# A change to a kernel

A Trainium2 kernel in raw Bass. Each change is traced through the code before it is run; then its result is given, and at the end why.

## The inputs

From the reference program:

~~~python
kernel_name = 'mk_gps_d1_gnn_r32_4b149e'
~~~

The reference program's inputs, by name, type and shape:

~~~text
x: float32 [3125, 256]
src: int32 [53125]
dst: int32 [53125]
edge_type_400: int32 [53125]
L0_gnn_rel1: float32 [400, 256]
L0_gnn_W_in1: float32 [256, 256]
L0_gnn_W_out1: float32 [256, 256]
L0_gnn_W_loop1: float32 [256, 256]
L0_gnn_b1: float32 [256]
L0_gnn_rel2: float32 [400, 256]
L0_gnn_W_in2: float32 [256, 256]
L0_gnn_W_out2: float32 [256, 256]
L0_gnn_W_loop2: float32 [256, 256]
L0_gnn_b2: float32 [256]
L0_gnn_res: float32 [1]
L0_gnn_mu_w: float32 [256, 256]
L0_gnn_mu_b: float32 [256]
L0_mix_Wq: float32 [4, 256, 256]
L0_mix_Wk: float32 [4, 256, 256]
L0_mix_Wv: float32 [4, 256, 256]
L0_mix_Wo: float32 [4, 256, 256]
L0_mix_bo: float32 [4, 256]
L0_mix_ln1_g: float32 [4, 256]
L0_mix_ln1_b: float32 [4, 256]
L0_mix_W1: float32 [4, 256, 1024]
L0_mix_b1: float32 [4, 1024]
L0_mix_W2: float32 [4, 1024, 256]
L0_mix_b2: float32 [4, 256]
L0_mix_ln2_g: float32 [4, 256]
L0_mix_ln2_b: float32 [4, 256]
L0_ffn_sW1: float32 [256, 256]
L0_ffn_sb1: float32 [256]
L0_ffn_sW2: float32 [256, 128]
L0_ffn_sb2: float32 [128]
L0_ffn_sW3: float32 [128, 256]
L0_ffn_sb3: float32 [256]
L0_ffn_eW1: float32 [4, 256, 128]
L0_ffn_eb1: float32 [4, 128]
L0_ffn_eW2: float32 [4, 128, 64]
L0_ffn_eb2: float32 [4, 64]
L0_ffn_eW3: float32 [4, 64, 256]
L0_ffn_eb3: float32 [4, 256]
L0_ffn_gW: float32 [256, 4]
L0_ffn_gb: float32 [4]
~~~

## The kernel

This version passes the check below. Parts that the changes do not touch are left out, as marked.

~~~python
from contextlib import ExitStack
import numpy as np
import concourse.bass as bass
from concourse import mybir
F32 = mybir.dt.float32
I32 = mybir.dt.int32
ALU = mybir.AluOpType
ACT = mybir.ActivationFunctionType
AX = mybir.AxisListType.X
ds = bass.ds
P = 128
D = 256
KC = D // P
T = 125
EP = P
GT = 5
# ... lines 17 to 21 left out
RING = 8
SLOTS = 4
UNIT = 2
WIN = 8
BLOCK = 4
CUT = 112
# ... lines 28 to 32 left out
def build(nc, io, out):
    N = io["x"].shape[0]
    E = io["src"].shape[0]
    L, _, FF = io["L0_mix_W1"].shape
    FC = FF // P
    NT = N // T
    NG = NT // GT
# ... lines 40 to 43 left out
    GL = 2
# ... lines 45 to 49 left out
        for gi in range(NG):
# ... lines 51 to 55 left out
    RU, UW, BU = RING // UNIT, WIN // UNIT, BLOCK // UNIT
    UNITS, WINS = STEPS2 // UNIT, STEPS2 // WIN
    assert all(n % UNIT == 0 for n in STEPS_FRONT + STEPS_JOINT + sum(STEPS_GROUP, ())) and RING == WIN
    SCH = STEPS // 2
# ... lines 60 to 63 left out
    NX = io["L0_ffn_eW1"].shape[0]
    EH2 = io["L0_ffn_eW2"].shape[2]
    SCALE = float(DH) ** -0.25
    AW = D + 1
    PD_INDICES, PD_ROWS, PD_FALLS, PD_KEYS = 3, 10, 25, 46
    EARLY = 15
    PAIR_ROWS = max(r for r in range(1, P + 1) if (E - 1) % r == 0)
# ... lines 71 to 77 stand in the diff
    rel2_d = nc.dram_tensor("second_relation_rows", [STEPS2 // BLOCK, P, BLOCK * D], F32, kind="Internal").ap()
    def group_rows(t, gi):
        return t[ds(gi * (GT * T), GT * T), :].rearrange("(j p) d -> p j d", p=T)
    with ExitStack() as ctx:
        def sb(name, shape, dt=F32):
            return ctx.enter_context(nc.sbuf_tensor(name, shape, dt))
        def sem(name):
            return ctx.enter_context(nc.semaphore(name))
        def bank(name):
            return ctx.enter_context(nc.psum_tensor(name, [P, 512], F32))
        ps_seg = [bank("ps_seg0"), bank("ps_seg1")]
        ps_hid = [bank("ps_hid0"), bank("ps_hid1")]
# ... lines 90 to 94 left out
        ps_two, ps_turn = [ps_dn, ps_kv], [ps_x1, ps_x2]
        xres = sb("xres", [T, NT, D])
        qT_all = sb("qT_all", [P, NT, KC * T])
        accp = sb("acc", [P, 2 * NT, AW])
        acc = accp[0:T]
# ... lines 100 to 107 left out
        bo_b = sb("bo_b", [T, D])
# ... lines 109 to 125 left out
        xh = sb("xh", [T, GT, D])
        hT = sb("hT", [P, GT, KC, T])
        gT = sb("gT", [P, 2, FC, T])
# ... lines 129 to 134 left out
        qrow = sb("qrow", [T, GT, D])
# ... lines 136 to 146 left out
        stat = sb("stat", [T, GT, 6])
        mv = sb("mv", [T, GT, 2])
        var = sb("var", [T, GT])
        seed = sb("seed", [T, GT], I32)
        rstd = sb("rstd", [T, GT])
        tmp = sb("tmp", [T, GT])
# ... lines 153 to 184 left out
        first, tile_of, base, place, bad = (scratch(SCH, 4) for _ in range(5))
# ... lines 186 to 211 left out
        hT_all = qT_all
        gone = last_buf(NT)
        lg, gate, gex = (last_buf(NT, NX) for _ in range(3))
        beat, beat2 = (last_buf(NT, NX, NX) for _ in range(2))
        assert last_at[0] <= 2 * NT * AW
        sb1p, sb2p, eb1p = b1p[:, 0:KC], b1p[:, KC:KC + 1], b1p[:, KC + 1:KC + 1 + NX]
        eb2p = ln2p[0:EH2].rearrange("p m c -> p (m c)")
        gateb = sb("gateb", [T, NX])
        START = {}
        def counted(name, start=0):
            s = sem(name)
            START[id(s)] = start
            return s
# ... lines 225 to 241 left out
        s_r2st = [counted(f"second_relations_stored{h}", 16) for h in range(RING // BLOCK)]
        s_r2ld = [sem(f"second_relations_loaded{b}") for b in range(2 * RING // BLOCK)]
        s_claim = sem("slot_claimed")
        s_msg = counted("messages_ready", RU + 1)
        s_seg = counted("segments_done", RU)
        s_acc = counted("acc_added", 3)
# ... lines 248 to 253 left out
        s_gadd = counted("general_added", 1)
# ... lines 255 to 260 left out
        s_xr = sem("x_ready")
        s_ln = sem("norm_dve")
        s_xha = sem("front_xh_ready")
        s_tra = counted("front_xh_transposed", 2)
        s_hTa = counted("front_hT_ready", 1)
        s_kv = sem("kv_done")
        s_kve = counted("kv_copied", 1)
        s_q = counted("q_done", 2)
        s_qe = counted("q_copied", 1)
# ... lines 270 to 276 left out
        s_ctx = counted("context_done", 1)
        s_cacc = counted("context_added", 1)
# ... lines 279 to 282 left out
        s_qtr = counted("q_transposed", 1)
        s_qTe = counted("qT_copied", 1)
# ... lines 285 to 289 left out
        s_ao = counted("attention_done", 1)
        s_xa = counted("x_attention_added", 1)
        s_xh = sem("xh_ready")
        s_tr = counted("xh_transposed", GT)
        s_hT = counted("hT_ready", 1)
        s_b2 = sem("ffn_bias_added")
        s_up = sem("hidden_done")
        s_gel = counted("gelu_done", 2)
        s_fo = counted("ffn_done", 1)
        s_xf = counted("x_ffn_added", 1)
# ... lines 300 to 302 left out
        s_sc = sem("sums_scaled")
        s_dtr = counted("dense_transposed", SLOTS)
        s_dT = counted("dense_T_ready", 1)
        s_dy = counted("dense_product_done", 2)
        s_db = counted("dense_biased", 2)
        s_dt = sem("dense_tanh")
# ... lines 309 to 328 stand in the diff
        s_e1 = sem("last_hidden1_done")
        s_e1a = counted("last_hidden1_ready", 1)
        s_e2 = sem("last_hidden2_done")
        s_e2a = counted("last_hidden2_ready", 1)
        s_eo = counted("experts_done", 1)
        s_ez = counted("row_combined", 1)
        block = ctx.enter_context(nc.Block())
        class Chain:
            def __init__(self, eng, s, base=0):
                self.eng, self.s, self.base, self.n = eng, s, base, 0
            def __call__(self, ins):
                ins.then_inc(self.s, 1)
                self.n += 1
            def wait(self):
                self.eng.wait_ge(self.s, self.base + self.n)
        def hold(eng, s, value):
            eng.wait_ge(s, value)
            eng.sem_inc(s_claim, 1)
        def inv_sqrt(dve, chain, variance, v, bits, y, t, between=lambda: None):
            chain(dve.tensor_scalar(v, variance, EPS, None, ALU.add))
            chain.wait()
            chain(dve.tensor_scalar(bits, v.bitcast(I32), 1, None, ALU.arith_shift_right))
            chain.wait()
            chain(dve.tensor_scalar(y.bitcast(I32), bits, -1.0, RSQRT_SEED, ALU.mult, ALU.add))
            for newton in range(3):
                if newton == 1:
                    between()
                chain.wait()
                chain(dve.scalar_tensor_tensor(t, y, -0.5, v, ALU.mult, ALU.mult))
                chain.wait()
                chain(dve.tensor_tensor(t, t, y, ALU.mult))
                chain.wait()
                chain(dve.scalar_tensor_tensor(y, t, 1.5, y, ALU.add, ALU.mult))
        def norm_stats(dve, chain, rows, between=lambda: None):
# ... lines 363 to 372 left out
        INV_STEPS = 3 + 9
        NORM_STEPS = 2 * GT + INV_STEPS
# ... lines 375 to 386 left out
        def transpose_rows(pe, dst, rows):
            for c in range(KC):
                ins = pe.transpose(dst[:, c * T:(c + 1) * T], rows[:, c * P:(c + 1) * P], ident[0:T, 0:T])
            return ins
        def pair(j):
            return j // 2 * 2, min(j // 2 * 2 + 2, GT)
        def columns(v):
            return v.rearrange("(c p) -> p c", p=P)
        MOVED = 2 * 16
        def rows_of(w):
            return w.rearrange("(c p) n -> p c n", p=P)
# ... lines 398 to 403 stand in the diff
                for j in range(1, AHEAD + 1):
                    tile(it * AHEAD + j, j, False, False)
            for t in range((NT - 2) // AHEAD * AHEAD + 1, NT):
                tile(t, t, False, t)
# ... lines 408 to 411 left out
        def marks(lay, gi):
            n = STEPS_GROUP[lay][gi] // UNIT
            if lay < L - 1:
# ... lines 415 to 440 left out
        mu_w, sW1, sW2, gW = (last_w(n, KC) for n in ("mu", "sW1", "sW2", "gW"))
# ... lines 442 to 445 left out
        def x_rows(gi):
            return xres[:, ds(gi * GT, GT), :]
        def x_row(t):
            return xres[:, ds(t, 1), :].rearrange("p o d -> p (o d)")
        def over_rows(b):
            return b[:, :].unsqueeze(1).broadcast_to([T, GT, D])
        def e2T_of(e):
            return e2T[:, e // 2, e % 2, :]
        def at_tile(b, t):
            return b[:, ds(t, 1), :].rearrange("p o n -> p (o n)")
# ... lines 456 to 461 left out
        def load_ln1(eng, lay):
            eng.dma_start(ln1p[:, 0, :], columns(io["L0_mix_ln1_g"][lay]),
                         allow_slow_non_contiguous=True).then_inc(s_wqkv, 16)
            eng.dma_start(ln1p[:, 1, :], columns(io["L0_mix_ln1_b"][lay]),
                         allow_slow_non_contiguous=True).then_inc(s_wqkv, 16)
# ... lines 467 to 472 left out
        def load_ln2(eng, lay):
            eng.dma_start(ln2p[:, 0, :], columns(io["L0_mix_ln2_g"][lay]),
                         allow_slow_non_contiguous=True).then_inc(s_ln2, 16)
            eng.dma_start(ln2p[:, 1, :], columns(io["L0_mix_ln2_b"][lay]),
                         allow_slow_non_contiguous=True).then_inc(s_ln2, 16)
        def load_b2(eng, lay):
            eng.dma_start(b2_b[:, :], io["L0_mix_b2"][lay].partition_broadcast(T)).then_inc(s_b2l, 16)
        def load_w1(eng, lay):
            eng.dma_start(w1, rows_of(io["L0_mix_W1"][lay])).then_inc(s_w1, 16)
            eng.dma_start(b1p[:, :], columns(io["L0_mix_b1"][lay]),
                         allow_slow_non_contiguous=True).then_inc(s_w1, 16)
# ... lines 484 to 504 left out
        def _(sp):
# ... lines 506 to 539 left out
            sp.dma_start(res_b[:, :], io["L0_gnn_res"].partition_broadcast(T)).then_inc(s_par, 16)
# ... lines 541 to 543 left out
            with sp.Fori(0, STEPS2 // RING) as it:
                for h in range(RING // BLOCK):
                    for u in range(h * BU, (h + 1) * BU):
                        sp.wait_ge(s_edge[u], it * (2 * 16 * UNIT) + 2 * 16 * UNIT)
                    sp.dma_start(rel2_d[ds(it * (RING // BLOCK) + h, 1)].rearrange("o p (s d) -> p (o s) d", d=D),
                                 rg[:, h * BLOCK:(h + 1) * BLOCK, D:]).then_inc(s_r2st[h], 16)
            sp.wait_ge(s_tr, DENSE_LAYER * NT + (DENSE_GROUP + 2) * GT)
            sp.wait_ge(s_qtr, ((DENSE_LAYER + 1) * NG + DENSE_GROUP - 1) * GT + 1)
# ... lines 552 to 554 left out
            for k in range(SLOTS):
                sp.wait_ge(s_h1[k], MOVED * (len(range(k, NT, SLOTS)) + 1))
            with sp.Fori(0, STEPS2 // (2 * RING)) as it:
                for b in range(len(s_r2ld)):
                    sp.wait_ge(s_msg, it * (2 * RU) + (UNITS + RU + 1 + (b + 1) * BU - 2 * RU))
                    sp.dma_start(rg2[:, b * BLOCK:(b + 1) * BLOCK, :].rearrange("p s d -> p (s d)"),
                                 rel2_d[ds(it * len(s_r2ld) + b, 1)].rearrange("o p n -> p (o n)")).then_inc(s_r2ld[b], 16)
            sp.wait_ge(s_tr, (L * NT + GT))
            dense_rows(1)
            for gi in range(NG):
                sp.wait_ge(s_ez, (gi + 1) * GT + 1)
                move(sp, group_rows(out, gi), x_rows(gi), s_out)
            sp.wait_ge(s_out, MOVED * NG)
        @block.gpsimd
        def _(pool):
# ... lines 570 to 579 left out
            pool.iota(iota_i, [[1, T]], base=0, channel_multiplier=0).then_inc(s_ppool, 1)
            pool.wait_ge(s_ppool, 1)
            pool.affine_select(out=ident[:, :], in_=ident[:, :], compare_op=ALU.not_equal, fill=1.0, base=0,
                               pattern=[[-1, P]], channel_multiplier=1)
            pool.affine_select(out=quad_first, in_=quad_first, compare_op=ALU.not_equal, fill=1.0, base=0,
# ... lines 585 to 589 left out
            pool.wait_ge(s_clr, 1)
            load_table(pool, 0, s_src)
            load_table(pool, 2, s_src)
            pool.memset(zeros[:, :], 0.0)
# ... lines 594 to 599 stand in the diff
                if g == 0:
                    pool.wait_ge(s_xn_st, MOVED * len(range(0, NG, 2)))
                    pool.wait_ge(s_xn_st2, MOVED * len(range(1, NG, 2)))
                    pool.wait_ge(s_rel, 32)
                else:
                    for k in range(SLOTS):
                        pool.wait_ge(s_h1[k], MOVED * (len(range(k, NT, SLOTS)) + 1))
                for step in range(STEPS2):
                    k = step % RING
                    if step % UNIT == 0:
                        pool.wait_ge(s_seg, g * UNITS + step // UNIT + 1)
                    pool.indirect_dma_start(
                        xg[:, k, 0:D], None, rows, bass.IndirectOffsetOnAxis(ap=idx_tab[:, step, 0:1], axis=0))\
                        .then_inc(s_edge[k // UNIT], 16)
                    if g == 0:
                        if k % BLOCK == 0:
                            pool.wait_ge(s_r2st[k // BLOCK], step // RING * 16 + 16)
# ... lines 617 to 622 stand in the diff
                        with pool.Fori(0, GHT) as i:
                            n = i + (g * 2 + half) * GHT
                            hold(pool, s_gadd, n * NT + 1)
                            for t, name in ((gsrc, "src"), (gtype, "edge_type_400"), (gdst, "dst")):
                                pool.dma_start(t, io[name][ds(i * T + half * SPLIT * T, T)].rearrange("(p o) -> p o", o=1),
                                               allow_slow_non_contiguous=True).then_inc(s_gidx, 16)
                            hold(pool, s_gidx, n * 48 + 48)
                            pool.indirect_dma_start(
                                xg[0:T, 0, 0:D], None, rows,
# ... lines 632 to 635 left out
                if g == 0:
                    with pool.Fori(0, NT) as t:
                        pool.wait_ge(s_sc, t + 1)
                        pool.tensor_copy(at_tile(acc, t), zeros[:, :])
# ... lines 640 to 671 stand in the diff
            p.wait()
            for hd in range(P // DH):
                dve.memset(head_mask[hd * DH:(hd + 1) * DH, hd * DH:(hd + 1) * DH], 1.0)
            for e in range(1, NX):
# ... lines 676 to 678 left out
            chain = Chain(dve, s_ln)
            for part_of in (range(EARLY), range(EARLY, NT)):
                for t in part_of:
                    if t % GT == 0:
                        dve.wait_ge(s_x[t // GT], MOVED)
# ... lines 684 to 702 left out
            class Edges:
# ... lines 704 to 710 left out
                def add(self, w):
                    dve.wait_ge(s_seg, self.g * UNITS + (UW * (w + 1) + RU))
                    for m in range(2):
                        dve.wait_ge(s_acc, (self.g * WINS + w) * 2 + (m + 3))
                        a = acc[:, ds(self.rows[m], 1), :].rearrange("p o n -> p (o n)")
                        dve.scalar_tensor_tensor(a, ps_seg[w % 2][0:T, 0:AW],
                                                 in_tile[:, ds(w, 1), m], a, ALU.mult, ALU.add).then_inc(s_acc, 1)
# ... lines 718 to 737 left out
                def stage(self, at):
                    base = (at - self.g * STEPS2) // UNIT
# ... lines 740 to 752 left out
            class Front:
# ... lines 754 to 760 left out
                def row(self, j):
                    return x_row(self.ga * GT + j)
                def stats(self, between):
                    hold(dve, s_xr, self.grp + 1)
                    stats_of("a", self.la, self.ga, self.row, between)
# ... lines 766 to 814 left out
            class Feed:
# ... lines 816 to 818 left out
                def row(self, j):
# ... lines 820 to 823 left out
                def stats(self, between, beside=lambda j: None):
                    def rows(j):
                        beside(j)
                        hold(dve, s_xa, self.tn + (j + 2))
                        return self.row(j)
                    stats_of("b", self.lay, self.gi, rows, between)
# ... lines 830 to 901 left out
            def joint(la, upto, one):
# ... lines 903 to 928 left out
                def beside(j):
                    if j + 1 < GT:
                        b.add_attention(j + 1)
# ... lines 932 to 1003 left out
            def general(g):
                hold(dve, s_acc, (g + 1) * (2 * WINS) + 3)
                with dve.If(dve.value_load(unsorted_i[0:1, 0:1], min_val=0, max_val=1) == 1):
                    for half in range(2):
                        dve.tensor_scalar(gedge, part[:, 0:1], float(half * SPLIT * T), None, ALU.add).then_inc(s_gkey, 1)
                        with dve.Fori(0, GHT) as i:
# ... lines 1010 to 1022 left out
                            with dve.Fori(0, NT) as d:
# ... lines 1024 to 1030 left out
                                dve.tensor_tensor(a, a, ps_seg[0][0:T, 0:AW], ALU.add).then_inc(s_gadd, 1)
                    hold(dve, s_gadd, (g + 1) * (GTILES * NT) + 1)
            def dense(g):
# ... lines 1034 to 1048 left out
                def scale(t, j):
                    dve.wait_ge(s_dtr, t + (g * NT + 1))
# ... lines 1051 to 1053 left out
                    ins.then_inc(s_sc, 1)
                def update(t, j):
                    dve.wait_ge(s_dt, t + (g * NT + 1))
                    v = result(t, j)
                    dve.scalar_tensor_tensor(v, v, res_b[:, 0:1], h_rows[j % AHEAD], ALU.mult, ALU.add).then_inc(s_hn, 1)
                def dense_tile(t, j, first, last):
                    if not last or last + 2 < NT:
                        scale(t + 2, j + 2)
                    dve.wait_ge(s_sc, t + (g * NT + 1))
                    dve.wait_ge(s_dy, t + (g * NT + 3))
                    if g == 0:
                        dve.wait_ge(s_h1[j % SLOTS], (MOVED * (t // SLOTS) if isinstance(t, int) else
                                                      (t - j) * (MOVED // SLOTS) + MOVED * (j // SLOTS)) + MOVED)
                    dve.tensor_tensor(result(t, j), ps_two[j % 2][0:T, 0:D], gb_b[:, :], ALU.add).then_inc(s_db, 1)
                    if not first:
# ... lines 1069 to 1079 stand in the diff
            p(dve.tensor_copy(ramp, ramp_i))
            p(dve.tensor_copy(enum, enum_i))
            dve.wait_ge(s_tabl, 16 * 6)
            p(dve.tensor_copy(step_rows_f[:, 1], step_rows[:, 1]))
# ... lines 1084 to 1090 left out
            p(dve.tensor_copy(first, ps_hid[0][0:SCH, 0:4]))
# ... lines 1092 to 1161 left out
            for lay in range(L):
# ... lines 1163 to 1167 left out
                        general(0)
                        dense(0)
                        dve.memset(v5s[0][:, :, :, P:P + 1], 1.0)
                    iteration(lay, gi, *edges.stage(at_group[lay, gi]))
# ... lines 1172 to 1225 stand in the diff
            dve.wait_ge(s_ege, 1)
            ed(dve.tensor_reduce(gone, lg, AX, ALU.add))
            ed.wait()
            ed(dve.reciprocal(gone, gone))
            ed.wait()
            ed(dve.tensor_tensor(gate, lg, spread(gone), ALU.mult))
# ... lines 1232 to 1234 left out
            dve.tensor_tensor(gex, gate, spread(gone), ALU.subtract).then_inc(s_egx, 1)
            g_own = gate.unsqueeze(3).broadcast_to([T, NT, NX, NX])
            g_oth = gate.unsqueeze(2).broadcast_to([T, NT, NX, NX])
# ... lines 1238 to 1258 left out
            ED0 = ed.base + ed.n
            with dve.Fori(0, NT) as t:
                ed = Chain(dve, s_ed, t * NX + ED0)
                dve.wait_ge(s_eo, t + 2)
                z = z_row(t)
                ed(dve.tensor_tensor(z, z, ps_kv[0:T, 0:D], ALU.add))
                for e in range(NX):
                    ed.wait()
                    o = (ps_kv[0:T, D:2 * D], ps_dn[0:T, 0:D], ps_dn[0:T, D:2 * D], ps_seg[0][0:T, 0:D])[e]
                    ins = dve.scalar_tensor_tensor(z, o, gate[:, ds(t, 1), e], z, ALU.mult, ALU.add)
                    if e < NX - 1:
                        ed(ins)
# ... lines 1271 to 1277 stand in the diff
                load_x(act, gi)
            act.wait_ge(s_const, 1)
            copy(hTa[0:1, 0, 0, 0:1], ones[0:1, 0:1])
            act.wait_ge(s_ln, LN_EARLY)
            for t in range(NT):
# ... lines 1283 to 1286 left out
                if t % GT == GT - 1:
                    ins.then_inc(s_xr, 1)
            class Front:
                k5, qrow = k5s[0], qrows[0]
# ... lines 1291 to 1293 left out
                def norm_out(self, j):
                    act.wait_ge(s_tra, self.tn + (j + 3))
                    act.wait_ge(s_q, self.tn + (j + 1 if j else 2))
# ... lines 1297 to 1299 left out
                    ins.then_inc(s_hTa, 1)
                def kv_out(self, j):
                    if j == 0:
                        act.wait_ge(s_ctx, self.grp + 1)
                    act.wait_ge(s_kv, self.tn + (j + 1))
                    copy(kv5[:, j, :, 0:P], ps_kv[0:T, :].rearrange("p (c d) -> p c d", d=P)).then_inc(s_kve, 1)
                def q_out(self, j):
                    if j == 0:
                        act.wait_ge(s_qtr, self.tn + 1)
                    act.wait_ge(s_q, self.tn + (j + 3))
                    if j < GT - 1:
                        act.wait_ge(s_tra, self.tn + (j + 4))
                    copy(qrow[:, j, :], ps_q[0:T, :]).then_inc(s_qe, 1)
                def k_exp(self):
                    act.wait_ge(s_km, self.grp * KM + (self.la + 8))
                    act.wait_ge(s_cacc, self.grp + 1)
# ... lines 1316 to 1318 left out
                def q_exp(self):
                    act.wait_ge(s_qs, self.grp + 1)
                    act.activation(self.qrow[:, :, :], self.qrow[:, :, :], ACT.Exp, scale=SCALE).then_inc(s_qx, 1)
                def qT_out(self):
                    if self.la:
                        act.wait_ge(s_ao, self.tn + (GT + 1 - NT))
                    for j in range(0, GT, 2):
                        z = pair(j)[1]
                        act.wait_ge(s_qtr, self.tn + (z + 1))
                        copy(qT_all[:, self.ga * GT + j:self.ga * GT + z, :],
                             ps_qT[j][0][:, 0:(z - j) * D].rearrange("p (j n) -> p j n", n=D)[:, :, 0:KC * T])\
                            .then_inc(s_qTe, z - j)
# ... lines 1331 to 1432 left out
            def iteration(lay, gi):
# ... lines 1434 to 1459 left out
                if lay < L - 1 and is_last(gi):
                    act.wait_ge(s_gel, (lay + 1) * (2 * NT) + 2)
                    load_w1(act, lay + 1)
                    act.wait_ge(s_hT, (lay + 1) * NT + 1)
# ... lines 1464 to 1478 left out
                if lay < L - 1 and is_last(gi):
                    act.wait_ge(s_fo, (lay + 1) * NT + 1)
                    load_w2(act, lay + 1)
            def dense(g):
                def dense_tanh(t, j):
                    act.wait_ge(s_db, t + (g * NT + 3))
                    row = h_new[j % SLOTS] if g == 0 else at_tile(acc, t)[:, 0:D]
                    act.activation(row, row, ACT.Tanh).then_inc(s_dt, 1)
                def dense_tile(t, j, first, last):
                    act.wait_ge(s_dtr, t + (g * NT + SLOTS + 1))
                    act.wait_ge(s_dy, t + (g * NT + 1))
                    copy(gT[:, j % 2, 0:4, :].rearrange("p f t -> p (f t)"), ps_hid[0][:, 0:4 * T])
# ... lines 1491 to 1498 stand in the diff
            front_tiles(fronts[0], None, fronts[1])
            act.wait_ge(s_tab, 1)
            for ga in range(1, NG):
                front_tiles(fronts[ga], fronts[ga - 1], None if is_last(ga) else fronts[ga + 1])
            act.wait_ge(s_ctx, NG)
            load_w1(act, 0)
            load_w2(act, 0)
            for lay in range(L):
                joint(lay)
                if lay < L - 1:
                    act.wait_ge(s_wqkv, (lay + 2) * (5 * 16))
                for gi in range(NG):
                    if dense_before(lay, gi):
                        act.wait_ge(s_ctx, (lay + 1) * NG + gi)
                        load_graph(act, 0)
# ... lines 1514 to 1540 stand in the diff
                    act.activation(gT[:, 0, f, :], ps_hid[0][:, f * T:(f + 1) * T], ACT.Relu, bias=sb1p[:, f:f + 1])
                for e in range(NX):
                    ins = act.activation(gT[:, 0, KC + e, :], ps_hid[1][:, e * T:(e + 1) * T], ACT.Relu, bias=eb1p[:, e:e + 1])
                ins.then_inc(s_e1a, 1)
                act.wait_ge(s_e2, t + 1)
                act.wait_ge(s_eo, t + 1)
                act.activation(gT[:, 1, 0, :], ps_x1[:, 0:T], ACT.Relu, bias=sb2p[:, 0:1])
                for e in range(NX):
                    ins = act.activation(e2T_of(e)[0:EH2], ps_x2[0:EH2, e * T:(e + 1) * T], ACT.Relu, bias=eb2p[:, e:e + 1])
# ... lines 1550 to 1556 stand in the diff
                def unit(self):
                    u = self.done
                    self.done += 1
                    if u % UW == 0:
                        pe.wait_ge(s_acc, (self.g * WINS + u // UW) * 2 + 1)
                    pe.wait_ge(s_msg, self.g * UNITS + (u + 2 + RU))
                    for s in range(u * UNIT, (u + 1) * UNIT):
                        ins = pe.matmul(ps_seg[u // UW % 2][0:T, 0:AW], hot[:, s % RING, :], xg[:, s % RING, :],
                                        start=s % WIN == 0, stop=s % WIN == WIN - 1)
                    ins.then_inc(s_seg, 1)
                def stage(self, at):
                    base = (at - self.g * STEPS2) // UNIT
# ... lines 1569 to 1572 left out
            class Front:
# ... lines 1574 to 1577 left out
                def turn(self, j):
                    if j == 0:
                        pe.wait_ge(s_qTe, self.tn + 1)
                    pe.wait_ge(s_hTa, self.tn + (j + 1))
                    pe.wait_ge(s_xha, self.tn + (j + 1))
                    transpose_rows(pe, ps_turn_a, xha[:, j % 2, :]).then_inc(s_tra, 1)
                def qkv(self, j):
                    pe.wait_ge(s_hTa, self.tn + (j + 2))
                    if j == 0:
                        pe.wait_ge(s_cacc, self.grp + 1)
                    pe.wait_ge(s_kve, self.tn + (j + 1))
# ... lines 1589 to 1591 left out
                    pe.wait_ge(s_qe, self.tn + (j + 1))
                    for c in range(KC):
                        ins = pe.matmul(ps_q[0:T, :], hTa[:, j % 2, c, :], wqkv[:, c, 0:D], start=c == 0, stop=c == KC - 1)
                    ins.then_inc(s_q, 1)
                def k_top(self):
                    pe.wait_ge(s_km, self.grp * KM + (self.la + 5))
                    pe.wait_ge(s_kve, self.tn + (GT + 1))
# ... lines 1599 to 1763 left out
            def iteration(lay, gi, upto):
# ... lines 1765 to 1827 left out
                if f:
                    if n:
                        pe.wait_ge(s_hT, n.tn + (GT + 1))
                    for j in range(2, GT):
                        f.turn_q(j)
            def general(g):
                hold(pe, s_acc, (g + 1) * (2 * WINS) + 3)
                with pe.If(pe.value_load(unsorted_i[0:1, 0:1], min_val=0, max_val=1) == 1):
                    with pe.Fori(0, GTILES * NT) as q:
                        pe.wait_ge(s_ghot, q + (g * (GTILES * NT) + 1))
                        pe.matmul(ps_seg[0][0:T, 0:AW], hot[0:T, 0, :], xg[0:T, 0, :], start=True, stop=True).then_inc(s_gseg, 1)
            def dense(g):
                pe.wait_ge(s_gw, (g + 1) * (4 * 16))
                n = (DENSE_LAYER * NG + DENSE_GROUP, L * NG)[g]
                pe.wait_ge(s_xf, n * GT + 1)
                pe.wait_ge(s_gel, n * (2 * GT) + 2)
                pe.wait_ge(s_cacc, (n + NG, L * NG + 1)[g])
                def turn_sums(t, j):
                    k, h = j % SLOTS, j % AHEAD
                    uses = len(range(h, NT, AHEAD))
                    pe.wait_ge(s_dT, t + (g * NT + 1))
                    pe.wait_ge(s_sc, t + (g * NT + 1))
                    pe.wait_ge(s_hx[h], (t - h) * (MOVED // AHEAD) + (g * (uses * MOVED) + MOVED))
                    for m in range(2):
                        transpose_rows(pe, ps_hid[0][:, m * KC * T:(m + 1) * KC * T], staged[k][m])
                    transpose_rows(pe, ps_hid[1], h_rows[h]).then_inc(s_dtr, 1)
                def dense_tile(t, j, first, last):
                    pe.wait_ge(s_dT, t + (g * NT + 2))
                    if not last or last + 1 < NT:
                        turn_sums(t + 1, j + 1)
                    pe.wait_ge(s_db, t + (g * NT + 1))
                    for m in range(3):
                        for c in range(KC):
                            ins = pe.matmul(ps_two[j % 2][0:T, 0:D], gT[:, j % 2, m * KC + c, :], wg[g][:, m, c, :],
# ... lines 1862 to 1869 stand in the diff
                for ch in range(4):
                    ins = pe.transpose(ps_tab[m][0:EP, ch * SCH:(ch + 1) * SCH], step_rows_f[:, m, ch, :], ident[0:SCH, 0:SCH])
                ins.then_inc(s_ppe, 1)
            pe.wait_ge(s_pdve, PD_INDICES)
# ... lines 1874 to 1876 left out
            pe.matmul(ps_hid[0][0:SCH, 0:4], quad_first, step_rows_f[:, 1, :, 0], start=True, stop=True).then_inc(s_ppe, 1)
# ... lines 1878 to 1883 left out
            pe.matmul(ps_hid[1][:, 0:1], ones[0:SCH, :], nspread, start=False, stop=True).then_inc(s_ppe, 1)
# ... lines 1885 to 1905 left out
            for lay in range(L):
                joint(lay, edges.stage(at_joint[lay]))
                if lay < L - 1:
# ... lines 1909 to 1911 left out
                        edges = Edges(1)
                        general(0)
                        dense(0)
                    iteration(lay, gi, edges.stage(at_group[lay, gi]))
# ... lines 1916 to 1959 stand in the diff
                for f in range(KC):
                    for c in range(KC):
                        pe.matmul(ps_hid[0][:, f * T:(f + 1) * T], sW1[:, c, f * P:(f + 1) * P], x[:, c, :],
                                  start=c == 0, stop=c == KC - 1)
                for e in range(NX):
                    for c in range(KC):
                        ins = pe.matmul(ps_hid[1][:, e * T:(e + 1) * T], eW1[:, e, c, :], x[:, c, :],
                                        start=c == 0, stop=c == KC - 1)
                ins.then_inc(s_e1, 1)
            def layer_2(t):
                pe.wait_ge(s_e2a, t + 1)
                pe.wait_ge(s_e1a, t + 2)
# ... lines 1972 to 1976 left out
            def layer_3(t):
                pe.wait_ge(s_e2a, t + 2)
                pe.wait_ge(s_ez, t + 1)
# ... lines 1980 to 1983 left out
                ins.then_inc(s_eo, 1)
# ... lines 1985 to 1992 left out
def kernel(**inputs):
# ... lines 1994 to 1996 left out
    arrays, io = {}, {}
    for name, value in inputs.items():
        a = np.ascontiguousarray(value)
        arrays[name] = a
        io[name] = nc.dram_tensor(name, a.shape, mybir.dt.from_np(a.dtype), kind="ExternalInput").ap()
# ... lines 2002 to 2004 left out
~~~

## The check

Each version is built for the chip and then run in the instruction-level simulator with its race detector on. The run must end, and the outputs must be finite and agree with the reference within bounds. A version can fail by a data race, a semaphore race, a deadlock, NaN or inf, wrong values, a read of memory that it has not written, or a refusal by the build. The simulator fills memory that was never written with NaN and refuses most reads of bytes that still belong to an earlier tile.

## Change 1, to the kernel above

~~~diff
--- before.py
+++ after.py
@@ -71,7 +71,7 @@
     PAIRS = (E - 1) // PAIR_ROWS
     GTILES = 2 * GHT
     KM = 8
-    LAST_LOADS = 15 + NX
+    LAST_LOADS = 11 + NX
     xn_d = nc.dram_tensor("xn_rows", [N, D], F32, kind="Internal").ap()
     h1_d = nc.dram_tensor("h1_rows", [N, D], F32, kind="Internal").ap()
     rel_d = nc.dram_tensor("relation_rows", [io["L0_gnn_rel1"].shape[0], 2 * D], F32, kind="Internal").ap()
@@ -309,20 +309,20 @@
         s_hn = sem("h_new_ready")
         s_h1 = [counted(f"h1_stored{k}", 32) for k in range(SLOTS)]
         s_azero = sem("acc_zeroed_again")
+        s_emw = sem("mu_weights_loaded")
         s_ew = sem("last_weights_loaded")
-        s_er = sem("x_added")
+        s_er = [sem(f"x_added{gi}") for gi in range(NG)]
         s_zp = sem("mu_bias_added")
         s_ed = sem("last_dve")
-        s_erow = sem("h2_rows_staged")
-        s_etr = counted("h2_transposed", GT)
-        s_eT = counted("h2T_ready", 1)
-        s_emu = counted("mu_done", 1)
-        s_emz = counted("mu_added", 1)
+        s_etr = sem("h2_transposed")
+        s_eT = sem("h2T_ready")
+        s_emu = sem("mu_done")
+        s_emz = sem("mu_added")
         s_exh = sem("last_xh_ready")
-        s_ext = counted("last_xh_transposed", GT)
-        s_exT = counted("last_xhT_ready", 1)
+        s_ext = sem("last_xh_transposed")
+        s_exT = sem("last_xhT_ready")
         s_elg = sem("gate_logits_done")
-        s_elr = counted("gate_logits_read", 1)
+        s_elr = sem("gate_logits_read")
         s_esb = sem("shared_bias_added")
         s_egx = sem("gates_shifted")
         s_ege = sem("gates_exp")
@@ -398,6 +398,16 @@
         def start(eng, *sems):
             for s in sems:
                 eng.sem_inc(s, START.pop(id(s)))
+        H2, MU, ZT = 2, 3, 11
+        LG = ZT + 1
+        DRAIN = LG + 2
+        def is_tile(t):
+            return 0 <= t < NT
+        def dense_and_last(tile, beside):
+            for t in range(NT + DRAIN):
+                if t < NT:
+                    tile(t, t, t == 0, t)
+                beside(t)
         def dense_tiles(eng, tile):
             tile(0, 0, True, False)
             with eng.Fori(0, (NT - 2) // AHEAD) as it:
@@ -594,6 +604,10 @@
             pool.memset(acc[:, :, :], 0.0).then_inc(s_zero, 1)
             for gi in range(1, NG, 2):
                 store_xn(pool, gi, s_xn_st2)
+            def add_x(gi):
+                pool.wait_ge(s_xr, NG * L + gi + 1)
+                for rows in (slice(0, CUT), slice(CUT, T)):
+                    pool.dma_start(x_rows(gi)[rows], group_rows(io["x"], gi)[rows], accum_op=ALU.add).then_inc(s_er[gi], 16)
             pool.wait_ge(s_idx, 1)
             for g in range(GL):
                 rows = (xn_d, h1_d)[g]
@@ -617,6 +631,9 @@
                         pool.indirect_dma_start(
                             rg[:, k, :], None, rel_d, bass.IndirectOffsetOnAxis(ap=idx_tab[:, step, 1:2], axis=0))\
                             .then_inc(s_edge[k // UNIT], 16)
+                if g == GL - 1:
+                    for gi in range(NG - 1):
+                        add_x(gi)
                 hold(pool, s_seg, (g + 1) * UNITS + RU)
                 with pool.If(pool.value_load(unsorted_i[0:1, 0:1], min_val=0, max_val=1) == 1):
                     for half in range(2):
@@ -640,32 +657,35 @@
                         pool.tensor_copy(at_tile(acc, t + NT), zeros[:, :]).then_inc(s_azero, 1)
             pool.wait_ge(s_xr, NG * (L + 1))
             for t, src in (
-                (mu_w, rows_of(io["L0_gnn_mu_w"])), (sW1, rows_of(io["L0_ffn_sW1"])), (sW2, rows_of(io["L0_ffn_sW2"])),
+                (bo_b[:, :], io["L0_gnn_mu_b"].partition_broadcast(T)), (mu_w, rows_of(io["L0_gnn_mu_w"])),
+                (gW, rows_of(io["L0_ffn_gW"])), (gateb[:, :], io["L0_ffn_gb"].partition_broadcast(T)),
+            ):
+                pool.dma_start(t, src, allow_slow_non_contiguous=True).then_inc(s_emw, 16)
+            add_x(NG - 1)
+            pool.wait_ge(s_emw, 16 * 4)
+            for gi in range(NG):
+                pool.wait_ge(s_er[gi], MOVED)
+                pool.tensor_tensor(x_rows(gi), x_rows(gi), over_rows(bo_b), ALU.add).then_inc(s_zp, 1)
+            for t, src in (
+                (sW1, rows_of(io["L0_ffn_sW1"])), (sW2, rows_of(io["L0_ffn_sW2"])),
                 (sW3, io["L0_ffn_sW3"]), (eW2, io["L0_ffn_eW2"].rearrange("e p n -> p e n")),
                 (eW3[0:EH2], io["L0_ffn_eW3"].rearrange("e p n -> p e n")),
                 (eW3[EH2:EH2 + 1], io["L0_ffn_eb3"].rearrange("(o e) n -> o e n", o=1)),
-                (gW, rows_of(io["L0_ffn_gW"])), (sb1p, columns(io["L0_ffn_sb1"])),
+                (sb1p, columns(io["L0_ffn_sb1"])),
                 (sb2p, columns(io["L0_ffn_sb2"])), (eb1p, io["L0_ffn_eb1"].rearrange("e p -> p e")),
                 (eb2p, io["L0_ffn_eb2"].rearrange("e p -> p e")),
-                (bo_b[:, :], io["L0_gnn_mu_b"].partition_broadcast(T)),
                 (b2_b[:, :], io["L0_ffn_sb3"].partition_broadcast(T)),
-                (gateb[:, :], io["L0_ffn_gb"].partition_broadcast(T)),
             ):
                 pool.dma_start(t, src, allow_slow_non_contiguous=True).then_inc(s_ew, 16)
             for e in range(NX):
                 pool.dma_start(eW1[:, e], rows_of(io["L0_ffn_eW1"][e])).then_inc(s_ew, 16)
-            for gi in range(NG):
-                pool.dma_start(x_rows(gi), group_rows(io["x"], gi), accum_op=ALU.add).then_inc(s_er, 16)
-            pool.wait_ge(s_er, 16 * NG)
             pool.wait_ge(s_ew, 16 * LAST_LOADS)
-            for gi in range(NG):
-                pool.tensor_tensor(x_rows(gi), x_rows(gi), over_rows(bo_b), ALU.add).then_inc(s_zp, 1)
             for gi in range(NG):
                 pool.wait_ge(s_exh, (gi + 1) * GT)
                 pool.tensor_tensor(x_rows(gi), x_rows(gi), over_rows(b2_b), ALU.add).then_inc(s_esb, 1)
         @block.vector
         def _(dve):
-            start(dve, s_gadd, s_msg, s_acc, s_xa, s_xf, s_db, s_emz, s_ez, s_elr, s_cacc)
+            start(dve, s_gadd, s_msg, s_acc, s_xa, s_xf, s_db, s_ez, s_cacc)
             p = Chain(dve, s_pdve)
             dve.memset(lmask[:, :, :], 0.0)
             p(dve.memset(head_mask[:, :], 0.0))
@@ -1069,11 +1089,55 @@
                         update(t - 1, j - 1)
                 scale(0, 0)
                 scale(1, 1)
-                dense_tiles(dve, dense_tile)
-                update(NT - 1, NT - 1)
-                hold(dve, s_hn, (g + 1) * NT)
                 if g == 0:
+                    dense_tiles(dve, dense_tile)
+                    update(NT - 1, NT - 1)
+                    hold(dve, s_hn, NT)
                     dve.wait_ge(s_azero, NT)
+                else:
+                    dense_and_last(dense_tile, lambda t: z_beside(t, update))
+            def z_row(t):
+                return x_row(t)
+            def logits(gi):
+                dve.wait_ge(s_elg, gi + 1)
+                dve.tensor_tensor(lg[:, gi * GT:(gi + 1) * GT, :], ps_seg[1][0:T, 0:GT * NX].rearrange("p (j e) -> p j e", e=NX),
+                                  gateb[:, :].unsqueeze(1).broadcast_to([T, GT, NX]), ALU.add).then_inc(s_elr, 1)
+            def z_beside(s, update):
+                if s == 0:
+                    dve.wait_ge(s_emw, 16 * 4)
+                if s == NT:
+                    update(NT - 1, NT - 1)
+                if s == GT:
+                    dve.wait_ge(s_sc, GL * NT - NT + GT + 2)
+                    dve.memset(acc[EH2:EH2 + 1, NT:NT + 2, 0:2 * T], 1.0).then_inc(s_ed, 1)
+                if s >= LG + GT and (s - LG) % GT == 0:
+                    logits((s - LG) // GT - 1)
+                t = s - MU - 1
+                gi, j = t // GT, t % GT
+                ed = Chain(dve, s_ed, gi * NORM_STEPS + 1 + j)
+                if is_tile(t):
+                    z = z_row(t)
+                    if j == 0:
+                        dve.wait_ge(s_zp, gi + 1)
+                        dve.wait_ge(s_exh, t)
+                    dve.wait_ge(s_emu, t + 1)
+                    dve.tensor_tensor(z, z, ps_seg[0][0:T, 0:D], ALU.add).then_inc(s_emz, 1)
+                    dve.wait_ge(s_emz, t + 1)
+                    ed(dve.bn_stats(stat[:, j, :], z))
+                    if j == GT - 1:
+                        ed.wait()
+                        for k in range(GT):
+                            ed(dve.bn_aggr(mv[:, k, :], stat[:, k, :]))
+                        ed.wait()
+                        inv_sqrt(dve, ed, mv[:, :, 1], var[:, :], seed[:, :], rstd[:, :], tmp[:, :])
+                        ed.wait()
+                for k in range(2):
+                    g1 = s - MU - 1 - GT - k
+                    if g1 >= 0 and g1 % GT == 0 and is_tile(g1):
+                        for i in (range(3), range(3, GT))[k]:
+                            row = at_tile(acc, g1 + i)[:, 0:D]
+                            dve.tensor_scalar(row, z_row(g1 + i), mv[:, i, 0:1], rstd[:, i:i + 1], ALU.subtract,
+                                              ALU.mult).then_inc(s_exh, 1)
             fronts = [Alone(0, ga) for ga in range(NG)]
             dve.wait_ge(s_const, 1)
             p(dve.tensor_copy(part[:, :], part_i))
@@ -1172,54 +1236,10 @@
             edges.flush()
             general(1)
             dense(1)
-            dve.wait_ge(s_ew, 16 * LAST_LOADS)
-            dve.memset(acc[EH2:EH2 + 1, NT:NT + 2, 0:2 * T], 1.0).then_inc(s_ed, 1)
-            def z_row(t):
-                return x_row(t)
-            def stage_h2(gi):
-                dve.wait_ge(s_etr, gi * GT + GT)
-                dve.tensor_copy(qrow[:, :, :], acc[:, ds(gi * GT, GT), 0:D]).then_inc(s_erow, 1)
-            def group_z(gi, last):
-                ed = Chain(dve, s_ed, gi * NORM_STEPS + 1)
-                def stats(j):
-                    hold(dve, s_emz, gi * GT + (j + 2))
-                    ed(dve.bn_stats(stat[:, j, :], z_row(gi * GT + j)))
-                dve.wait_ge(s_zp, gi + 1)
-                for j in range(GT):
-                    dve.wait_ge(s_emu, gi * GT + (j + 2))
-                    z = z_row(gi * GT + j)
-                    dve.tensor_tensor(z, z, ps_two[j % 2][0:T, 0:D], ALU.add).then_inc(s_emz, 1)
-                    if j:
-                        stats(j - 1)
-                if not last:
-                    stage_h2(gi + 1)
-                stats(GT - 1)
-                hold(dve, ed.s, ed.base + ed.n)
-                for j in range(GT):
-                    ed(dve.bn_aggr(mv[:, j, :], stat[:, j, :]))
-                ed.wait()
-                inv_sqrt(dve, ed, mv[:, :, 1], var[:, :], seed[:, :], rstd[:, :], tmp[:, :])
-                hold(dve, ed.s, ed.base + ed.n)
-                for j in range(GT):
-                    dve.wait_ge(s_ext, gi * GT + (j + 1))
-                    dve.tensor_scalar(xh[:, j, :], z_row(gi * GT + j), mv[:, j, 0:1], rstd[:, j:j + 1], ALU.subtract,
-                                      ALU.mult).then_inc(s_exh, 1)
-            def logits(gi):
-                dve.wait_ge(s_elg, gi + 1)
-                dve.tensor_tensor(lg[:, ds(gi * GT, GT), :], ps_seg[1][0:T, 0:GT * NX].rearrange("p (j e) -> p j e", e=NX),
-                                  gateb[:, :].unsqueeze(1).broadcast_to([T, GT, NX]), ALU.add).then_inc(s_elr, 1)
-            stage_h2(0)
-            group_z(0, False)
-            with dve.Fori(0, NG - 2) as it:
-                group_z(it + 1, False)
-                logits(it)
-            group_z(NG - 1, True)
-            logits(NG - 2)
-            logits(NG - 1)
             ed = Chain(dve, s_ed, NG * NORM_STEPS + 1)
             def spread(v):
                 return v.unsqueeze(2).broadcast_to([T, NT, NX])
-            dve.wait_ge(s_elr, NG + 1)
+            dve.wait_ge(s_elr, NG)
             ed(dve.tensor_reduce(gone, lg, AX, ALU.max))
             ed.wait()
             dve.tensor_tensor(lg, lg, spread(gone), ALU.subtract).then_inc(s_egx, 1)
@@ -1271,7 +1291,7 @@
                 ins.then_inc(s_ez, 1)
         @block.scalar
         def _(act):
-            start(act, s_hTa, s_kve, s_qe, s_qTe, s_hT, s_gel, s_dT, s_eT, s_exT, s_e1a, s_e2a)
+            start(act, s_hTa, s_kve, s_qe, s_qTe, s_hT, s_gel, s_dT, s_e1a, s_e2a)
             def copy(dst, src):
                 return act.activation(dst, src, ACT.Identity)
             for gi in range(1, NG, 2):
@@ -1491,8 +1511,24 @@
                     copy(gT[:, j % 2, 4:6, :].rearrange("p f t -> p (f t)"), ps_hid[1][:, 0:2 * T]).then_inc(s_dT, 1)
                     if not first:
                         dense_tanh(t - 1, j - 1)
-                dense_tiles(act, dense_tile)
-                dense_tanh(NT - 1, NT - 1)
+                if g == 0:
+                    dense_tiles(act, dense_tile)
+                    dense_tanh(NT - 1, NT - 1)
+                else:
+                    dense_and_last(dense_tile, lambda t: turned_beside(t, dense_tanh))
+            def turned_beside(s, dense_tanh):
+                if s == NT:
+                    dense_tanh(NT - 1, NT - 1)
+                t = s - 1 - H2
+                if is_tile(t):
+                    act.wait_ge(s_etr, t + 1)
+                    if t >= GT:
+                        act.wait_ge(s_emu, t - GT + 1)
+                    copy(hT[:, t % GT, :, :].rearrange("p c t -> p (c t)"), ps_turn[t % 2][:, 0:KC * T]).then_inc(s_eT, 1)
+                t = s - 1 - ZT
+                if is_tile(t):
+                    act.wait_ge(s_ext, t + 1)
+                    copy(hT_all[:, t, :], ps_turn[t % 2][:, 0:KC * T]).then_inc(s_exT, 1)
             act.wait_ge(s_wqkv, 5 * 16)
             fronts = [Alone(0, ga) for ga in range(NG)]
             fronts[0].norm_out(0)
@@ -1514,27 +1550,12 @@
                         dense(0)
                     iteration(lay, gi)
             dense(1)
-            act.wait_ge(s_ew, 16 * LAST_LOADS)
-            act.wait_ge(s_ed, 1)
-            def h2_T(gi):
-                for j in range(GT):
-                    act.wait_ge(s_etr, gi * GT + (GT + j + 1))
-                    copy(hT[:, j, :, :].rearrange("p c t -> p (c t)"), ps_turn[j % 2][:, 0:KC * T]).then_inc(s_eT, 1)
-            def z_T(gi):
-                for j in range(GT):
-                    act.wait_ge(s_ext, gi * GT + (GT + j + 1))
-                    copy(gT[:, j % 2, 0:KC, :].rearrange("p c t -> p (c t)"), ps_hid[j % 2][:, 0:KC * T])
-                    copy(hT_all[:, ds(gi * GT + j, 1), :].rearrange("p o n -> p (o n)"), ps_hid[j % 2][:, 0:KC * T])\
-                        .then_inc(s_exT, 1)
-            h2_T(0)
-            with act.Fori(0, NG - 1) as gi:
-                h2_T(gi + 1)
-                z_T(gi)
-            z_T(NG - 1)
             for m in range(2):
                 act.wait_ge(s_egx, m + 1)
                 gates = (lg, gex)[m]
                 act.activation(gates, gates, ACT.Exp).then_inc(s_ege, 1)
+            act.wait_ge(s_ew, 16 * LAST_LOADS)
+            act.wait_ge(s_ed, 1)
             with act.Fori(0, NT) as t:
                 act.wait_ge(s_e1, t + 1)
                 for f in range(KC):
@@ -1550,7 +1571,7 @@
                 ins.then_inc(s_e2a, 1)
         @block.tensor
         def _(pe):
-            start(pe, s_seg, s_tra, s_q, s_tr, s_ao, s_fo, s_dy, s_dtr, s_emu, s_ctx, s_qtr, s_etr, s_ext, s_eo, *s_h1, *s_r2st)
+            start(pe, s_seg, s_tra, s_q, s_tr, s_ao, s_fo, s_dy, s_dtr, s_ctx, s_qtr, s_eo, *s_h1, *s_r2st)
             class Edges:
                 def __init__(self, g):
                     self.g, self.done = g, 0
@@ -1862,8 +1883,43 @@
                                             start=m == 0 and c == 0, stop=m == 2 and c == KC - 1)
                     ins.then_inc(s_dy, 1)
                 turn_sums(0, 0)
-                dense_tiles(pe, dense_tile)
-                pe.wait_ge(s_db, (g + 1) * NT + 2)
+                if g == 0:
+                    dense_tiles(pe, dense_tile)
+                    pe.wait_ge(s_db, NT + 2)
+                else:
+                    dense_and_last(dense_tile, mu_beside)
+                    pe.wait_ge(s_db, GL * NT + 2)
+            def mu_beside(s):
+                t = s - H2
+                if is_tile(t):
+                    pe.wait_ge(s_hn, NT + t + 1)
+                    if t >= ZT - H2 - 1:
+                        pe.wait_ge(s_exT, t - (ZT - H2 - 2))
+                    transpose_rows(pe, ps_turn[t % 2], at_tile(acc, t)[:, 0:D]).then_inc(s_etr, 1)
+                t = s - MU
+                if is_tile(t):
+                    if t == 0:
+                        pe.wait_ge(s_emw, 16 * 4)
+                    pe.wait_ge(s_eT, t + 1)
+                    pe.wait_ge(s_emz, t)
+                    for c in range(KC):
+                        ins = pe.matmul(ps_seg[0][0:T, 0:D], hT[:, t % GT, c, :], mu_w[:, c, :], start=c == 0, stop=c == KC - 1)
+                    ins.then_inc(s_emu, 1)
+                t = s - ZT
+                if is_tile(t):
+                    pe.wait_ge(s_exh, t + 1)
+                    transpose_rows(pe, ps_turn[t % 2], at_tile(acc, t)[:, 0:D]).then_inc(s_ext, 1)
+                t = s - LG
+                if is_tile(t):
+                    j = t % GT
+                    pe.wait_ge(s_exT, t + 1)
+                    if j == 0:
+                        pe.wait_ge(s_elr, t // GT)
+                    for c in range(KC):
+                        ins = pe.matmul(ps_seg[1][0:T, j * NX:(j + 1) * NX], hT_all[:, t, c * T:(c + 1) * T], gW[:, c, :],
+                                        start=c == 0, stop=c == KC - 1)
+                    if j == GT - 1:
+                        ins.then_inc(s_elg, 1)
             fronts = [Alone(0, ga) for ga in range(NG)]
             pe.wait_ge(s_const, 1)
             def turn_table(m):
@@ -1916,44 +1972,7 @@
             general(1)
             dense(1)
             pe.wait_ge(s_ew, 16 * LAST_LOADS)
-            pe.wait_ge(s_hn, GL * NT)
-            def mu_group(gi):
-                dn = gi * GT
-                def turn_h2(j):
-                    pe.wait_ge(s_eT, dn + (j if j else 1))
-                    pe.wait_ge(s_erow, gi + 1)
-                    transpose_rows(pe, ps_turn[j % 2], qrow[:, j, :]).then_inc(s_etr, 1)
-                turn_h2(0)
-                for j in range(GT):
-                    if j + 1 < GT:
-                        turn_h2(j + 1)
-                    pe.wait_ge(s_eT, dn + (j + 2))
-                    pe.wait_ge(s_emz, dn + (j if j else 1))
-                    for c in range(KC):
-                        ins = pe.matmul(ps_two[j % 2][0:T, 0:D], hT[:, j, c, :], mu_w[:, c, :], start=c == 0, stop=c == KC - 1)
-                    ins.then_inc(s_emu, 1)
-            def logit_group(gi):
-                dn = gi * GT
-                def turn_z(j):
-                    pe.wait_ge(s_exT, dn + (j if j else 1))
-                    pe.wait_ge(s_exh, dn + (j + 1))
-                    transpose_rows(pe, ps_hid[j % 2], xh[:, j, :]).then_inc(s_ext, 1)
-                turn_z(0)
-                for j in range(GT):
-                    if j + 1 < GT:
-                        turn_z(j + 1)
-                    if j == 0:
-                        pe.wait_ge(s_elr, gi + 1)
-                    pe.wait_ge(s_exT, dn + (j + 2))
-                    for c in range(KC):
-                        ins = pe.matmul(ps_seg[1][0:T, j * NX:(j + 1) * NX], gT[:, j % 2, c, :], gW[:, c, :], start=c == 0,
-                                        stop=c == KC - 1)
-                ins.then_inc(s_elg, 1)
-            mu_group(0)
-            with pe.Fori(0, NG - 1) as gi:
-                mu_group(gi + 1)
-                logit_group(gi)
-            logit_group(NG - 1)
+            pe.wait_ge(s_emz, NT)
             def layer_1(t):
                 x = hT_all[:, ds(t, 1), :].rearrange("p o (c t) -> p (o c) t", c=KC)
                 pe.wait_ge(s_e1a, t + 1)
~~~

### Trace

1. The diff in order.
   - `LAST_LOADS` goes from 15+NX to 11+NX.
   - `s_emw` is new and `s_er` becomes one semaphore per group. `s_erow` goes. `s_etr`, `s_eT`, `s_emu`, `s_emz`, `s_ext`, `s_exT` and `s_elr` lose their start counts.
   - `H2, MU, ZT = 2, 3, 11`, `LG = 12` and `DRAIN = 14` appear, with `dense_and_last`.
   - Pool: `add_x` splits the accumulating x load at CUT and runs early for groups 0..NG-2. Loads split into an `s_emw` set (bo_b, mu_w, gW, gateb) and an `s_ew` set.
   - DVE: `z_beside` and `logits` replace `group_z` and `stage_h2`, touching xres, acc, stat, mv, lg, ps_seg[0] and ps_seg[1].
   - ACT: `turned_beside` fills hT and hT_all from ps_turn; the `s_ew`/`s_ed` waits move after the gate exps.
   - PE: `mu_beside` replaces `mu_group` and `logit_group`; the bias wait becomes `s_emz >= NT`.

2. Load counts. The `s_ew` list now holds sW1, sW2, sW3, eW2, eW3, the eb3 row, sb1p, sb2p, eb1p, eb2p and b2_b: 11, plus NX eW1 loads. That equals `LAST_LOADS`. The `s_emw` list has 4 entries and every waiter asks for 64, its full total.

3. Does `s_er[gi]` reach its wait? Two DMAs (partitions 0..111 and 112..124) add 16 each, so 32 = `MOVED`. The Trainium skill's DMA page says that the full increment means all data landed, and the wait takes the full sum of both. The two ranges are disjoint, so neither accumulate touches the other's bytes. The early issue rests on `s_xr >= NG*L+gi+1`; the deciding increments of the last layer are left out.

4. Start counts. The names that lost `counted` also leave the `start(...)` lists of DVE, ACT and PE: `s_emz, s_elr`, `s_eT, s_exT` and `s_emu, s_etr, s_ext`. The new waits count from 0: `s_eT, t + 1` follows t+1 copies, and `s_elr, NG` matches NG logits. These agree.

5. PSUM banks. During dense(1) the products use ps_hid and ps_two. The new work uses ps_turn (`ps_x1, ps_x2`) and ps_seg, so the banks are separate from the dense ones. ps_seg[0]: the mu matmul for t waits for `s_emz >= t`, after DVE read tile t-1. ps_turn[t%2]: `mu_beside` transposes h2 tile s-2 and z tile s-11, which have opposite parities at each s, so they use different banks. At s=11, h2 tile 9 goes to bank 1 and z tile 0 to bank 0. The h2 transposes from t=8 on wait for `s_exT >= t-7`, and at t=10 (s=12) that is 3-fold checked by number: `s_exT >= 3`.

6. That last number needs testing: at s=12 the issued z transposes are t=0 only (s=11), so is `s_exT >= 3` reachable?

7. Correction to step 6: the wait is `t - (ZT - H2 - 2)` = t - 7, guarded by `t >= ZT - H2 - 1` = 8. At s=10, t=8, it asks `s_exT >= 1`. The first z transpose is issued at s = ZT = 11, so `s_ext` is still 0, and ACT's copy for tile 0, which waits for `s_ext >= 1`, cannot have run. PE is in order: at s=10 it would be held on an increment that only its own s=11 transpose can lead to. `s_exT` has no start count and its only printed increment is in `turned_beside`. This is a self-made cycle unless something blocks earlier.

8. DVE's `z_beside`. `t = s - MU - 1` = s-4. For s=4 to 8, tiles 0 to 4 are added, `bn_stats` is taken, and at t=4 (s=8) the aggregation and `inv_sqrt` run. The chain base is `gi * NORM_STEPS + 1 + j`. Before the aggregation the wait is 0+1+4+1 = 6: one memset at s=5 and five stats. Then 5 + 12 more gives 23 = 22+1, the next base. The counts fit.

9. When are the normalised rows written? `g1 = s - MU - 1 - GT - k` equals 0 at s=9 for k=0 (rows 0 to 2) and at s=10 for k=1 (rows 3 and 4). The `tensor_scalar` line that writes these five rows is the only printed one that increments `s_exh`, declared `sem("last_xh_ready")` without a start.

10. What waits for it in the same call? At s=9, t=5 and j=0, so DVE meets `dve.wait_ge(s_zp, gi + 1)` and `dve.wait_ge(s_exh, t)`, that is `s_exh >= 5`. The `for k in range(2)` loop stands after this block. At that moment `s_exh` is 0: no row has been issued, three would follow later in this same call, and two more only at s=10. DVE waits for its own later instructions.

11. Could another engine supply the five? Pool, PE and DVE only wait on `s_exh` in the printed code, and the old writers in `group_z` are removed. The first group is harmless because `s_exh >= 0` holds. The loop must reach s=9: `EARLY = 15` with `range(EARLY, NT)` and groups of five makes NT well above 9.

12. Does anything stop DVE before s=9? The memset at s=5 waits for `s_sc >= NT+7`; `scale(7)` has already been issued at s=5, giving NT+8. `s_emu >= t+1` at s needs PE step s-1, whose `s_hn` wait needs DVE step s-2. That is satisfiable, so DVE arrives at the wait.

13. Memory in this window. The memset covers acc tiles NT and NT+1, whose sums `scale` read long before, under `s_sc`. The placing of lg inside the acc tail is left out; its first write is at s=17, after the stall. hT slots are reused with `s_emu >= t-4`, which is the reader of that slot. Operands are legal: Pool touches no PSUM, and DVE takes one PSUM input.

14. Forecast. Two waits are circular in every schedule: DVE at s=9 asks for five `s_exh` increments that it issues afterwards, and PE at s=10 asks for an `s_exT` that needs its own s=11 transpose. Everything downstream, including the expert layers and the output stores, stays behind them. The early accumulating x load depends on unseen lines and is only a possible fault; the hang is certain. The run is expected never to end.

Verdict before the run: it deadlocks (chance of passing: 4 in 100).

### Result

The version deadlocked.

~~~text
DeadlockException: Deadlock detected!
simulate(): machine quiescent with 18 timeline(s) still parked — deadlock:
  Core 0: DVE waits for an instruction of its own.
  The program has branches, so an instruction said to be still to come may never run.
  Core 0: DVE is stuck at I-13848 (EventSemaphore, just before kernel.py:1124): last_xh_ready (Sem221) is 0 and must be >= 5. DVE I-13852 (TensorScalarPtr, kernel.py:1139) would add 1, but comes 3 instructions after this wait, on the same engine; 24 more instructions would add to it.
  Core 0: PL is stuck at I-5211 (TensorTensor, kernel.py:685): last_xh_ready (Sem221) is 0 and must be >= 5. DVE I-13852 (TensorScalarPtr, kernel.py:1139) would ad
~~~

## Trying a fix

Steps 9 and 10 found it: `last_xh_ready` is `s_exh`, the 5 is `s_exh, t` at t=5. Only rewriting `mv` and `rstd` needs that wait, so it belongs at j=4. Step 7's `s_exT` wait is circular too: only z tile s-12 must be copied.

~~~diff
--- before.py
+++ after.py
@@ -1120,5 +1120,4 @@
                     if j == 0:
                         dve.wait_ge(s_zp, gi + 1)
-                        dve.wait_ge(s_exh, t)
                     dve.wait_ge(s_emu, t + 1)
                     dve.tensor_tensor(z, z, ps_seg[0][0:T, 0:D], ALU.add).then_inc(s_emz, 1)
@@ -1127,4 +1126,5 @@
                     if j == GT - 1:
                         ed.wait()
+                        dve.wait_ge(s_exh, gi * GT)
                         for k in range(GT):
                             ed(dve.bn_aggr(mv[:, k, :], stat[:, k, :]))
@@ -1894,6 +1894,6 @@
                 if is_tile(t):
                     pe.wait_ge(s_hn, NT + t + 1)
-                    if t >= ZT - H2 - 1:
-                        pe.wait_ge(s_exT, t - (ZT - H2 - 2))
+                    if t > ZT - H2:
+                        pe.wait_ge(s_exT, t - (ZT - H2))
                     transpose_rows(pe, ps_turn[t % 2], at_tile(acc, t)[:, 0:D]).then_inc(s_etr, 1)
                 t = s - MU
~~~

At s=13 the five rows issued at s=9 and s=10 let `s_exh >= 5` pass before `bn_aggr` rewrites `mv`. On PE, s=12 asks `s_exT >= 1`, fed by the transpose at s=11, which guards bank 0. The other printed waits look back to reachable steps. The remaining risk is in left-out lines: where `lg` lies in the acc tail, written from s=17 while `scale` still reads sums, and the early x load. That keeps the chance moderate. Chance of passing: 77 in 100.

The patched version passed the check.

The run confirms the two changed waits together; neither hunk was tested alone, and the patched version was not run on a chip. The patch cures both cycles and gives up no part of the change: `bn_aggr` still waits for the rows that read `mv`, and an h2 transpose still waits for the z copy out of its bank. The forecast's risks, the place of `lg` and the early x load, rested on left-out lines. No further place to mend shows.

## Why change 1 failed

The rule is that an in-order engine cannot pass a wait that only its own later instructions can meet, directly or through another engine. It comes from the code and the message. Before the change, `group_z` issued a group's rows before the next group's adds, and `turn_z` used `ps_hid`, apart from the h2 transposes.

A chip would hang too: the Trainium skill's page on hangs lists unsatisfiable waits as a cause, and its TensorE page gives VectorE a strict FIFO.

The trace in hindsight. The verdict was right. Step 10 decided it, and steps 9 and 11 showed that no other engine adds to `s_exh`. One clause of step 11 is false: it says that DVE only waits on `s_exh`, while DVE also issues the only increments, as step 9 says.

Step 7's second cycle recounts, but the failing run could not reach it. At s=9 PE's mu matmul for tile 6 asks `s_emz >= 6`, and the sixth add, for tile 5, stands in `z_beside` after the wait that holds DVE. So the first fault hid the second, and mending `s_exh` alone would have brought PE to s=10 and its own stall. The "unless something blocks earlier" of step 7 was the right reserve.

The early `add_x` of step 3 rests on left-out `s_xr` increments; the patched version keeps it and passed. The counts of steps 4 and 8 recount correctly. The last clause of step 1 is false: no bias wait becomes `s_emz >= NT`. The bias wait on `s_db` stays after the tile loop, and `s_emz, NT` takes the place of the work of `mu_group` and `logit_group` before `layer_1`. Step 5 has the banks and the number right, but the code's `s_exT >= 3` at t=10 asks for too much: at s=12 only z tile 0 has been transposed, and a count of 1 is what bank 0 needs.

To carry over. When a grouped loop is rewritten as one skewed software pipeline, list for each wait the step at which the same engine issues, or feeds, the increments it needs. Check the first step where the threshold becomes positive, including the order of blocks inside one call. Go on past the first cycle found, since it can hide the next.
